# A change to a kernel

A Trainium2 kernel in raw Bass. Each change is traced through the code before it is run; then its result is given, and at the end why.

## The inputs

From the reference program:

~~~python
kernel_name = 'mk_flamingo_gated_d2_seqx_r8_045f1e'
~~~

The reference program's inputs, by name, type and shape:

~~~text
x: float32 [4, 256, 256]
ctx_1024: float32 [4, 1601, 128]
g_xattn: float32 [2]
g_ffn: float32 [2]
L0_xattn_Wq: float32 [256, 256]
L0_xattn_bq: float32 [256]
L0_xattn_Wk: float32 [128, 256]
L0_xattn_bk: float32 [256]
L0_xattn_Wv: float32 [128, 256]
L0_xattn_bv: float32 [256]
L0_xattn_Wkv_dca: float32 [128, 512]
L0_xattn_bkv_dca: float32 [512]
L0_xattn_qn_w: float32 [16]
L0_xattn_qn_b: float32 [16]
L0_xattn_kn_w: float32 [16]
L0_xattn_kn_b: float32 [16]
L0_xattn_kn_dca_w: float32 [16]
L0_xattn_kn_dca_b: float32 [16]
L0_xattn_Wo: float32 [256, 256]
L0_xattn_bo: float32 [256]
L0_ffn_gate_w: float32 [256, 32]
L0_ffn_w_gate: float32 [32, 256, 96]
L0_ffn_w_up: float32 [32, 256, 96]
L0_ffn_w_down: float32 [32, 96, 256]
L1_xattn_Wq: float32 [256, 2048]
L1_xattn_Wk: float32 [128, 2048]
L1_xattn_Wv: float32 [128, 2048]
L1_xattn_Wo: float32 [2048, 256]
L1_xattn_gq: float32 [128]
L1_xattn_gk: float32 [128]
L1_ffn_Wr: float32 [64, 256]
L1_ffn_router_bias: float32 [64]
L1_ffn_affinity: float32 [64, 4]
L1_ffn_te_W1: float32 [128, 256]
L1_ffn_te_b1: float32 [128]
L1_ffn_te_W2: float32 [4, 128]
L1_ffn_te_b2: float32 [4]
L1_ffn_Wg: float32 [64, 256, 64]
L1_ffn_Wu: float32 [64, 256, 64]
L1_ffn_Wd: float32 [64, 64, 256]
L1_ffn_Sg: float32 [2, 256, 256]
L1_ffn_Su: float32 [2, 256, 256]
L1_ffn_Sd: float32 [2, 256, 256]
~~~

## The kernel

This version passes the check below. Parts that the changes do not touch are left out, as marked.

~~~python
from contextlib import ExitStack
import numpy as np
import concourse.bass as bass
from concourse import mybir
F32 = mybir.dt.float32
F32R = mybir.dt.float32r
BF16 = mybir.dt.bfloat16
ALU = mybir.AluOpType
ACT = mybir.ActivationFunctionType
AX = mybir.AxisListType.X
P = 128
B, SQ, D = 4, 256, 256
KV, C = 1601, 128
NT = B * SQ // P
KD = D // P
# ... lines 16 to 21 stand in the diff
KREST = KMAIN - P * (KT - 1)
DROW = P // 2
KC = P * (KT - 1)
HG = 4
NG = H0 // HG
SCALE0 = D0 ** -0.5
E0, I0, TOP0 = 32, 96, 8
U0 = E0 * I0 // P
PIECES0 = (((0, 0, 96, 0), (1, 0, 32, 96)), ((1, 32, 64, 0), (2, 0, 64, 64)), ((2, 64, 32, 0), (3, 0, 96, 32)))
CAP = 2 * (B * SQ * TOP0 // E0)
# ... lines 32 to 41 left out
E1, F1, TOP1, ND = 64, 64, 4, 4
NSH = 2
TOPS = 8
# ... lines 45 to 49 left out
def primed(count):
    return count + PRIME
class Steps:
    def __init__(self, eng, sem):
        self.eng, self.sem, self.n, self.i, self.per = eng, sem, 0, None, 0
    def did(self, ins):
        ins.then_inc(self.sem, 1)
        self.n += 1
    def wait(self):
        self.eng.wait_ge(self.sem, self.n if self.i is None else self.i * self.per + self.n)
    def do(self, ins):
        self.did(ins)
        self.wait()
    def enter(self, i, per):
        self.i, self.per, self.first = i, per, self.n
# ... lines 65 to 73 left out
def visit_work(b, v):
    more = b + 1 < B
    first = {0: ("keys", b, 1, 0), 1: ("keys", b, 1, 1), 2: ("keys", b, 1, 2), 3: ("keys", b, 1, 3)}
    second = {2: ("query", b, 1), 7: ("sums", b, 0), 8: ("query", b, 2), 13: ("sums", b, 1), 14: ("query", b, 3),
# ... lines 78 to 83 stand in the diff
        second.update({20: ("keys", b + 1, 0, 1), 21: ("keys", b + 1, 0, 2)})
    return first.get(v), second.get(v)
# ... lines 86 to 94 left out
MISC = misc_numbers()
def program(nc, a, out, stages=4):
    ctx = ExitStack()
    with ctx:
        def sem(name):
            return ctx.enter_context(nc.semaphore(name))
        def sb(name, shape, dt=F32, scope=ctx):
            return scope.enter_context(nc.sbuf_tensor("s_" + name, shape, dt))
        ps = ctx.enter_context(nc.psum_tensor("ps", [P, 8, 512], F32))
        x = sb("x", [P, NT, D])
        xn = sb("xn", [P, NT, D])
        xnT = sb("xnT", [P, KD, NT * P])
        ident = sb("ident", [P, P])
        ones = sb("ones", [P, 8])
        tg = sb("tg", [P, 4])
        bn = sb("bn", [P, NT, 6])
# ... lines 111 to 116 stand in the diff
        wdca0 = sb("wdca0", [P, 2 * D], scope=sa)
        wo0 = sb("wo0", [P, KD, D], scope=sa)
        bq0 = sb("bq0", [P, D], scope=sa)
        bkv0 = sb("bkv0", [P, 2, 2 * D], scope=sa)
        bo0 = sb("bo0", [P, D], scope=sa)
# ... lines 122 to 127 left out
        kx = sb("kx", [P, KT, H0, D0], scope=sa)
# ... lines 129 to 141 left out
        tri = sb("tri", [P, P], BF16)
        onesb = sb("onesb", [P, P], BF16)
        g1 = sb("g1", [P, 4])
        g1r = sb("g1r", [P, 3, D1])
        zb = sb("zb", [P, HALF], BF16)
# ... lines 147 to 153 stand in the diff
        te1 = sb("te1", [P, KD, P], scope=sc)
        teb1 = sb("teb1", [P, 1], scope=sc)
# ... lines 156 to 161 left out
        rl = sb("rl", [P, NT, E1 + TOPS - TOP1], scope=sc)
        rr = sb("rr", [P, NT, E1 + TOPS - TOP1], scope=sc)
        re = sb("re", [P, NT, E1], scope=sc)
        rw = sb("rw", [P, NT, E1], scope=sc)
        m8 = sb("m8", [P, NT, TOPS], scope=sc)
        rsm = sb("rsm", [P, 6, NT], scope=sc)
        selb = sb("selb", [P, NT, E0], BF16, scope=sc)
        pre = sb("pre", [P, NT, E0], BF16, scope=sc)
# ... lines 170 to 173 left out
        xT = sb("xT", [P, 2, KD, NT * P], F32R, scope=sc)
# ... lines 175 to 189 left out
        rq1 = sb("rq1", [P, 2, H1], scope=se)
# ... lines 191 to 209 left out
        w0s = nc.dram_tensor("w0s", (E0, NT * P), F32, kind="Internal").ap()
        w1s = nc.dram_tensor("w1s", (E1, NT * P), F32, kind="Internal").ap()
        wvT1 = wkv1[:, 0:H1 * C].rearrange("p (h c) -> p h c", h=H1)
        wo1 = wkv1[:, H1 * C:].rearrange("p (h n) -> p h n", h=H1)
        S = {n: sem(n) for n in (
            "x_loaded gates_loaded w0_loaded small0_loaded ctxT0_loaded "
            "router_loaded w1_loaded ctx1_loaded0 ctx1_loaded1 stored "
            "consts_made ident_made dve_steps act_steps pool_steps tanh_made "
            "ln_var ln_std ln_done ln_turned xnT_act xnT_dve "
# ... lines 219 to 225 stand in the diff
            "m1_made m1_read bound1_ready "
            "k1_made k1_squared k1_reduced k1_var k1_std rk1_ready sums_zeroed q1_scale wk_hi wk_lo ctxT_hi ctxT_lo ctx_kept "
            "q1_made q1_read q1_var q1_std q1_normed q1_turned q1T_ready qq_made qq_hi qq_read "
            "scores1 probs1 p_hi p_hid p_lo ctx_low pv1 summed o1_read den_made den_read y1_made y1_added").split()}
# ... lines 230 to 245 stand in the diff
                if q0 is None:
# ... lines 247 to 262 left out
        def slot_free(eng, b, hp, t):
            old, back = (t - 4, 0) if 4 <= t < KT - 1 else (t + 8, 1) if t < 4 else (t, 1)
            eng.wait_ge(s.summed, primed(at((KT - 1) * 8 * b, hp, KT - 1, max(old, 1) - (KT - 1) * back)))
            if old in SPLIT1:
                eng.wait_ge(s.p_lo, primed(at(len(SPLIT1) * 8 * b, hp, len(SPLIT1), SPLIT1.index(old) + 1 - len(SPLIT1) * back)))
            else:
                eng.wait_ge(s.pv1, primed(at(KT * 8 * b, hp, KT, old + 1 - KT * back)))
        def pair_free(eng, b, hp, t):
            n = SPLIT1.index(t) - RING1
            old, back = (SPLIT1[n], 0) if n >= 0 else (SPLIT1[n + len(SPLIT1)], 1)
# ... lines 273 to 288 stand in the diff
        def pe_zero(pe):
# ... lines 290 to 293 left out
        def pe_up(pe, u0, i, j, loaded):
            slot, half = j // 2 % 2, j % 2
            n = slice(half * HALF, (half + 1) * HALF)
            if half == 0:
                pe.wait_ge(s.w_split, loaded)
            for g in range(2):
                if g == 0:
                    pe.wait_ge(s.silu_made, at(u0, i, 4, j))
                else:
                    pe.wait_ge(s.h_made, primed(at(u0, i, 4, j)))
                ops = [(k, w, x_) for k in range(KD) for w, x_ in PRODUCT]
                for c, (k, w, x_) in enumerate(ops):
                    ins = nc.tensor.matmul(ps[:, 4 + g, :], wgus[:, slot, w, g, k, :], xT[:, x_, k, n],
                                           start=c == 0, stop=c == len(ops) - 1)
                ins.then_inc(s.u_made if g else s.g_made, 1)
# ... lines 309 to 326 left out
        MISCBANK, SUMBANK = 7, 6
# ... lines 328 to 348 left out
        def _(sp):
# ... lines 350 to 363 left out
            for j, (name, row, first) in enumerate((("qnw", 0, 0), ("qnw", 1, 0), ("knwb", 0, 0), ("knwb", 1, 0))):
                sp.dma_start(wcol[:, j:j + 1], a[name][0, row, first:first + P].rearrange("(p o) -> p o", o=1)).then_inc(s.kcol_loaded, 16)
# ... lines 366 to 369 left out
            for dst, src in ((bnd[:], a["bnd"]), (bo0[:], a["bo0"]),
# ... lines 371 to 376 stand in the diff
                    for g in (2 * half, 2 * half + 1):
# ... lines 378 to 401 left out
            def shares0(i, m, free):
                slot, w = m % 2, s.bslot1 if m % 2 else s.bslot0
                if free is not None:
                    sp.wait_ge(s.h1_made, primed(free))
# ... lines 406 to 436 stand in the diff
                    unit0(i, m, i * 6 + (m - 1))
                    shares0(i, m, i * 12 + (2 * m - 2))
# ... lines 439 to 476 left out
            def shares1(e, slot, free):
                w = s.bslot1 if slot else s.bslot0
                sp.wait_ge(s.h1_made, primed(free))
                for j in range(2):
                    sp.dma_start(wB[j * F1:(j + 1) * F1, slot, :], w1s[bass.ds(e * 2 + j, 1), :].to_broadcast([F1, NT * P])).then_inc(w, 16)
            for j in range(2 * NSH):
# ... lines 483 to 489 stand in the diff
                for slot in range(2):
# ... lines 491 to 494 left out
        def _(pool):
            me = Steps(pool, s.pool_steps)
            g_ = nc.gpsimd
            me.do(g_.memset(ident[:], 0.0))
            g_.affine_select(out=ident[:], in_=ident[:], compare_op=ALU.not_equal, fill=1.0, base=0,
                             pattern=[[-1, P]], channel_multiplier=1).then_inc(s.ident_made, 1)
# ... lines 501 to 505 left out
            for j in range(2):
# ... lines 507 to 510 left out
                me.do(g_.affine_select(out=vg[DROW:DROW + 32, j, KT, :], in_=vg[DROW:DROW + 32, j, KT, :], compare_op=ALU.is_gt, fill=0.0,
                                       base=DCA, pattern=[[0, H0 * (D0 + 1) + D0 - 1]], channel_multiplier=-1))
            pool.sem_inc(s.vg_ones, 1)
            pool.wait_ge(s.q0_read, 4)
            for b in range(B):
# ... lines 516 to 518 left out
                if b:
                    pool.wait_ge(s.misc_made, MISC["query", b - 1, NG - 1] + 1)
                pairs = qn[:, TB * b:TB * b + TB].rearrange("p t (n h) d -> p (t n) (h d)", h=2)
                g_.tensor_copy(qd[:], pairs.unsqueeze(2).to_broadcast([P, TB * H0 // 2, COPIES, 2 * D0])).then_inc(s.q_scaled, 1)
                r = s1[:, 0:KT * H0].rearrange("p (t h) -> p t h", h=H0)
                for g in (2, 3):
# ... lines 525 to 539 stand in the diff
                pool.wait_ge(s.wslot1 if slot else s.wslot0, loaded)
# ... lines 541 to 550 left out
                g_.tensor_tensor(ds[1], d, ds[0].bitcast(F32), ALU.subtract).then_inc(s.wd_split, 1)
            if stages < 2:
# ... lines 553 to 560 stand in the diff
                    split_weights(slot, i * 96 + 96, i * 4 + (2 * slot - 2), i * 4 + (2 * slot - 1))
# ... lines 562 to 565 left out
            g_.tensor_tensor(wk1[:, 1, :], stage[:, 0:H1 * D1], wk1[:, 0, :].bitcast(F32), ALU.subtract).then_inc(s.wk_lo, 1)
# ... lines 567 to 589 left out
        def _(act):
# ... lines 591 to 614 left out
            for c in range(4):
                m = MISC["keys", 0, 0, c]
                act.wait_ge(s.misc_made, m + 1)
                n, part = (HALF, 1) if c < 3 else (P, 2)
                for j in range(part):
                    cols = slice(j * n // part, (j + 1) * n // part)
                    ins = nc.scalar.activation(p0[:, c, cols], ps[:, misc_bank(m), cols], ACT.Identity,
# ... lines 622 to 627 stand in the diff
                    act.wait_ge(s.scores0, primed(n + 1))
                    act.wait_ge(s.pv0, primed(n - 3))
                    col = 26 if step % KT == KT - 1 else 24
                    nc.scalar.activation(p0[:, n % 4, :], ps[:, 2 * (n % 3):2 * (n % 3) + 2, :].rearrange("p a n -> p (a n)"),
                                         ACT.Exp, bias=bsm[:, col:col + 1], scale=SCALE0).then_inc(s.probs0, 1)
                    if b < B - 1:
                        if step in SQUARE:
# ... lines 635 to 651 stand in the diff
                return
# ... lines 653 to 662 stand in the diff
                nc.scalar.copy(ctxT1[:, 0, 0:KV], stage[:, 0:KV]).then_inc(s.ctxT_hi, 1)
# ... lines 664 to 666 left out
                nc.scalar.copy(ctx1[:, 0], st[:, 0:KT - 1, :]).then_inc(s.ctx_kept, 1)
# ... lines 668 to 701 left out
                with act.Fori(0, H1 // 2) as hp:
                    k = KT * 8 * b
                    for t in range(KT):
# ... lines 705 to 711 left out
                        if t in HI_ACT:
                            pair_free(act, b, hp, t)
                            act.wait_ge(s.probs1, primed(at(k, hp, KT, t + 1)))
                            nc.scalar.copy(ps1[:, SPLIT1.index(t) % RING1, 0, :], p1[:, SLOT1[t], :, :].rearrange("p a n -> p (a n)")).then_inc(s.p_hi, 1)
# ... lines 716 to 729 stand in the diff
                act_ffn(act, u0 + 8, i, range(4), u0)
            act_keep(act, 1)
        @block.tensor
        def _(pe):
            pe.wait_ge(s.ident_made, 1)
            def bank_free(m):
                pe.wait_ge(s.misc_read, primed(m - 3 if m <= MISC["query", 0, 0] else m))
            def project(b, t):
# ... lines 738 to 754 left out
            def turn_queries(b, g):
# ... lines 756 to 763 left out
            def turn_keys(b, half, c):
# ... lines 765 to 767 left out
                bank_free(m)
# ... lines 769 to 774 stand in the diff
                pe.wait_ge(s.o0_read, primed(b * NG + g + 1))
                bank_free(m)
                for k in range(4):
                    ins = nc.tensor.transpose(ps[:, MISCBANK, k * P:(k + 1) * P], oT0[:, k * P:(k + 1) * P], ident[:])
                ins.then_inc(s.misc_made, 1)
# ... lines 780 to 812 left out
            for c in range(4):
                turn_keys(0, 0, c)
            turn_queries(0, 0)
# ... lines 816 to 822 stand in the diff
            for n in range(3):
                scores_at(n)
            for b in range(B):
                for v, (step, tiles) in enumerate(VISITS):
                    n = b * STEPS0 + step
                    first, second = visit_work(b, v)
# ... lines 829 to 832 left out
                    if tiles == 3:
# ... lines 834 to 876 stand in the diff
                    if j < 3:
                        pe_up(pe, 0, i, j + 1, i * 2 + ((j + 1) // 2 + 1))
# ... lines 879 to 990 left out
                pair(H1 // 2 - 1, False)
# ... lines 992 to 998 stand in the diff
                                           start=k == 0, stop=k == KD - 1)
            ins.then_inc(s.logits_made, 1)
# ... lines 1001 to 1007 left out
            u0, first = 2 * U0, U0 + 2 * NSH
            def turn_dataset():
                pe.wait_ge(s.td_ready, 1)
                nc.tensor.transpose(ps[0:ND, 6, 0:B], td[:, 3, :], ident[0:B, 0:B]).then_inc(s.td_turned, 1)
            def affinities():
                pe.wait_ge(s.tdT_ready, 1)
                for b in range(B):
# ... lines 1015 to 1021 stand in the diff
            pe.wait_ge(s.xT_lo, 3)
            pe_up(pe, u0, None, 0, U0 + 1)
            pe.wait_ge(s.xT_lo, 4)
# ... lines 1025 to 1051 left out
        def _(dve):
            v = nc.vector
            me = Steps(dve, s.dve_steps)
            def statistics(tiles):
                for t in tiles:
                    me.did(v.bn_stats(bn[:, t, :], x[:, t, :]))
                me.wait()
                for t in tiles:
                    me.did(v.bn_aggr(mv[:, t, :], bn[:, t, :]))
# ... lines 1061 to 1078 stand in the diff
                m = MISC["proj", b, t]
                if b == 0 and t == 0:
                    dve.wait_ge(s.vg_ones, 1)
                    dve.wait_ge(s.w1_centered, 1)
                dve.wait_ge(s.misc_made, m + 1)
# ... lines 1084 to 1216 left out
            def read_sums(b, g):
                m = MISC["sums", b, g]
                dve.wait_ge(s.misc_made, m + 1)
                o = ps[:, MISCBANK, :].rearrange("p (n d) -> p n d", d=2 * D0)
                me.do(v.reciprocal(rd0[:], o[:, :, D0]))
                v.tensor_tensor(on0[:], o[:, :, 0:D0], bc(rd0[:], D0), ALU.mult).then_inc(s.misc_read, 1)
                dve.wait_ge(s.misc_read, primed(m + 1))
# ... lines 1224 to 1229 stand in the diff
                    take_turned(0)
# ... lines 1231 to 1251 left out
            for b in range(B):
# ... lines 1253 to 1260 left out
                for t in range(KT):
# ... lines 1262 to 1271 left out
                    if t == 9:
# ... lines 1273 to 1278 stand in the diff
                        sum_squares(b + 1, 1)
                if more:
# ... lines 1281 to 1289 left out
                if more:
# ... lines 1291 to 1293 left out
                    read_keys(b + 1, 0, 2)
# ... lines 1295 to 1305 stand in the diff
                if last:
                    ins.then_inc(s.x_updated, 1)
                    dve.wait_ge(s.x_updated, last)
                else:
# ... lines 1310 to 1325 stand in the diff
            def ffn(u0, i, halves, q0):
                for j in halves:
# ... lines 1328 to 1339 left out
                    v.tensor_tensor(hw[:, j % 2, :], sg[:] if q0 is None else hh[:], ps[:, 5, :], ALU.mult).then_inc(s.h_made, 1)
# ... lines 1341 to 1368 stand in the diff
            v.tensor_copy(yT[:, 0:2, :], ps[:, 0:2, :]).then_inc(s.yT_kept, 1)
# ... lines 1370 to 1466 left out
            update(acc1[:, 4:8, :].rearrange("p t n -> p (t n)"), 1, 1, 3)
# ... lines 1468 to 1476 stand in the diff
            me.do(v.tensor_tensor(td[:, 1, :], ps[0:B, 6, 0:ND], teb2[:], ALU.add))
            me.do(v.tensor_reduce(td[:, 2, 0:1], td[:, 1, :], AX, ALU.max))
            v.tensor_scalar(td[:, 0, :], td[:, 1, :], td[:, 2, 0:1], None, ALU.subtract).then_inc(s.tl_shifted, 1)
# ... lines 1480 to 1482 left out
            v.tensor_scalar(td[:, 3, :], td[:, 1, :], td[:, 2, 1:2], 0.5, ALU.mult, ALU.mult).then_inc(s.td_ready, 1)
            u0 = 2 * U0
# ... lines 1485 to 1491 stand in the diff
            me.do(v.tensor_tensor(rr[:, :, 0:E1].rearrange("p (b t) e -> p b t e", t=TB), rr[:, :, 0:E1].rearrange("p (b t) e -> p b t e", t=TB),
                                  ps[:, 6, 0:B * E1].rearrange("p (b e) -> p b e", b=B).unsqueeze(2).to_broadcast([P, B, TB, E1]), ALU.add))
# ... lines 1494 to 1500 stand in the diff
            for t in range(NT):
                me.did(v.max(m8[:, t, :], rl[:, t, 0:E1]))
            me.wait()
# ... lines 1504 to 1512 left out
            me.do(v.scalar_tensor_tensor(out=rsm[:, 2, :], in0=rsm[:, 3, :], scalar=1e-8, in1=rsm[:, 1, :],
                                         op0=ALU.mult, op1=ALU.add))
# ... lines 1515 to 1521 stand in the diff
            dve.wait_ge(s.down_done, primed(2 + 2 * U0 + 8 + E1 - 1))
# ... lines 1523 to 1577 left out
~~~

## The check

Each version is built for the chip and then run in the instruction-level simulator with its race detector on. The run must end, and the outputs must be finite and agree with the reference within bounds. A version can fail by a data race, a semaphore race, a deadlock, NaN or inf, wrong values, a read of memory that it has not written, or a refusal by the build. The simulator fills memory that was never written with NaN and refuses most reads of bytes that still belong to an earlier tile. The race detector takes semaphore waits and drains, with what follows from them, as order. Queue order serves between TensorE's matmuls and transposes, except in the row-tile case below; on another engine it does not order a compute instruction's write after an earlier compute instruction's read, whatever the distance. It also counts as data races, when nothing orders them, two engines on one PSUM bank and 32-partition quadrant, reads included; two matmuls from different row tiles of one tiling mode into one bank and quadrant; and two Pool instructions in which different Q7 cores both read or both write the same 16 partitions, the cores being counted from each operand's start partition. A wait on an engine's compute instruction covers its earlier compute instructions. Most reads of SBUF or PSUM bytes last written under another tensor's name are refused, padding included.

## Change 1, to the kernel above

~~~diff
--- before.py
+++ after.py
@@ -16,6 +16,9 @@
 TB = SQ // P
 KT = -(-KV // P)
 HALF = 512
+TURN_ACT = (0, 2, 5, 7, 9)
+TURN_DVE = (0, 2, 3, 5, 7)
+TURN_LN = (0, 1, 3, 4)
 H0, D0 = 16, 16
 DCA = 16
 KMAIN = KV - DCA
@@ -78,6 +81,8 @@
               19: ("sums", b, 2)}
     if b:
         second[0] = ("sums", b - 1, NG - 1)
+    if not more:
+        first.update({15: ("ctx", 0), 16: ("ctx", 1)})
     if more:
         first.update({4 + t: ("proj", b + 1, t) for t in range(KT)})
         first.update({20: ("keys", b + 1, 0, 0), 21: ("query", b + 1, 0), 22: ("keys", b + 1, 0, 3)})
@@ -111,6 +116,8 @@
         mv = sb("mv", [P, NT, 2])
         lnv = sb("lnv", [P, NT])
         lnr = sb("lnr", [P, NT])
+        gatew = sb("gatew", [P, KD, E0])
+        unit_rows = sb("unit_rows", [2, P])
         sa = ExitStack()
         wq0 = sb("wq0", [P, KD, D], scope=sa)
         wkv0 = sb("wkv0", [P, 2 * D], scope=sa)
@@ -147,7 +154,6 @@
         sc = ExitStack()
         wtf = sb("wtf", [E1, NT * P], scope=sc)
         wB = sb("wB", [P, 2, NT * P], scope=sc)
-        gatew = sb("gatew", [P, KD, E0], scope=sc)
         wr1 = sb("wr1", [P, KD, E1], scope=sc)
         rb1 = sb("rb1", [P, E1], scope=sc)
         aff1 = sb("aff1", [ND, E1], scope=sc)
@@ -219,7 +225,7 @@
             "kcol_loaded pad_zeroed vg_ones q0_made q0_read bound_sq bound_root bound0_ready "
             "wkv_loaded w0_centered w1_centered misc_made misc_read k_squared k_sq_read k_var k_std k_inverse k_scaled k_scaled_rest q_scaled qz_ready kst_ready "
             "kT_landed00 kT_landed01 kT_landed10 kT_landed11 kT_landed20 kT_landed21 kT_landed30 kT_landed31 wq_centered kf_made scores0 probs0 pv0 o0_read "
-            "ctx_made cx_turned cxT_act y0_made x_updated "
+            "ctx_made cx_turned cxT_act y0_made x_updated gate_loaded rows_made share_made "
             "logits_made aff_made r_shifted r_exp sel_ready pos_made w_ready w_turned wT_ready "
             "xm_ready te_made te_gelu tl_made tl_shifted tl_exp td_ready td_turned tdT_ready "
             "g_made u_made silu_made h1_made h_made hs_hi hs_lo down_done wslot0 wslot1 bslot0 bslot1 wT_stored yT_kept yT_act y_turned w_split wd_split xT_hi xT_lo "
@@ -230,16 +236,24 @@
         s = type("Sems", (), S)
         xf = a["x"].rearrange("b s d -> (b s) d").rearrange("(t p) d -> p t d", p=P)
         of = out.rearrange("b s d -> (b s) d").rearrange("(t p) d -> p t d", p=P)
+        def act_std(act, k, cols=slice(0, NT), half=0):
+            act.wait_ge(s.ln_var, TURN_LN[k] + half + 1)
+            nc.scalar.activation(lnr[:, cols], lnv[:, cols], ACT.Sqrt).then_inc(s.ln_std, 1)
+        def act_take(act, k, half, chunks=(0,)):
+            for c in chunks:
+                act.wait_ge(s.ln_turned, 16 * k + 8 * half + 4 * (c + 1))
+                nc.scalar.copy(xnT[:, c, half * HALF:(half + 1) * HALF], ps[:, 2 * half + c, :]).then_inc(s.xnT_act, 1)
         def act_turn(act, k):
-            act.wait_ge(s.ln_var, k + 1)
-            nc.scalar.activation(lnr[:], lnv[:], ACT.Sqrt).then_inc(s.ln_std, 1)
-            for j in range(2):
-                act.wait_ge(s.ln_turned, 16 * k + 8 * j + 4)
-                nc.scalar.copy(xnT[:, 0, j * HALF:(j + 1) * HALF], ps[:, 2 * j, :]).then_inc(s.xnT_act, 1)
-        def act_split(act, k):
-            for j in range(KD):
-                act.wait_ge(s.xnT_dve if j else s.xnT_act, 2 * (k + 1))
-                nc.scalar.copy(xT[:, 0, j, :], xnT[:, j, :]).then_inc(s.xT_hi, 1)
+            act_std(act, k)
+            for half in range(2):
+                act_take(act, k, half)
+        def turned(eng, k, half):
+            eng.wait_ge(s.xnT_act, TURN_ACT[k] + (half + 2 if k == 1 else half + 1))
+            eng.wait_ge(s.xnT_dve, TURN_DVE[k] + (half if k == 1 else half + 1))
+        def act_split(act, k, half):
+            turned(act, k, half)
+            n = slice(half * HALF, (half + 1) * HALF)
+            nc.scalar.copy(xT[:, 0, :, n], xnT[:, :, n]).then_inc(s.xT_hi, 1)
         def act_ffn(act, u0, i, halves, q0):
             for j in halves:
                 act.wait_ge(s.g_made, at(u0, i, 4, j + 1))
@@ -273,16 +287,18 @@
             eng.wait_ge(s.pv1, primed(at(KT * 8 * b, hp, KT, old + 1 - KT * back)))
         def rk_col(t, hp, j, r):
             return rk1[0:r, t, bass.ds(hp * 2 + j, 1)]
+        def pe_turn_half(pe, k, half):
+            pe.wait_ge(s.ln_done, NT * k + NT // 2 * (half + 1))
+            for c in range(KD):
+                for t in range(4):
+                    nc.tensor.transpose(ps[:, 2 * half + c, t * P:(t + 1) * P], xn[:, 4 * half + t, c * P:(c + 1) * P],
+                                        ident[:]).then_inc(s.ln_turned, 1)
         def pe_turn_start(pe, k):
-            for j in range(4):
-                pe.wait_ge(s.ln_done, NT * k + NT // 2 * (j // 2 + 1))
-                for t in range(4):
-                    tt = 4 * (j // 2) + t
-                    nc.tensor.transpose(ps[:, j, t * P:(t + 1) * P], xn[:, tt, (j % 2) * P:(j % 2 + 1) * P],
-                                        ident[:]).then_inc(s.ln_turned, 1)
+            for half in range(2):
+                pe_turn_half(pe, k, half)
         def pe_turn_end(pe, k):
-            pe.wait_ge(s.xnT_act, 2 * (k + 1))
-            pe.wait_ge(s.xnT_dve, 2 * (k + 1))
+            for half in range(2):
+                turned(pe, k, half)
         def pe_turn(pe, k):
             pe_turn_start(pe, k)
             pe_turn_end(pe, k)
@@ -371,6 +387,7 @@
                              (wo0[:], a["L0_xattn_Wo"].rearrange("(k p) n -> p k n", p=P))):
                 sp.dma_start(dst, src).then_inc(s.small0_loaded, 16)
             sp.dma_start(tg[:], a["gates"]).then_inc(s.gates_loaded, 16)
+            sp.dma_start(gatew[:], a["L0_ffn_gate_w"].rearrange("(k p) n -> p k n", p=P)).then_inc(s.gate_loaded, 16)
             def place_keys(b, half):
                 for part, cols in enumerate((slice(0, 8 * P), slice(8 * P, KT * P))):
                     sp.wait_ge(s.kst_ready, 4 * b + 2 * half + part + 1)
@@ -406,31 +423,30 @@
                 for de, c, n, r in PIECES0[m % 3]:
                     e = i * 8 + (m // 3 * 4 + de)
                     sp.dma_start(wB[r:r + n, slot, :], w0s[bass.ds(e, 1), :].to_broadcast([n, NT * P])).then_inc(w, 16)
-            def store_shares(dst, E, k):
-                sp.wait_ge(s.wT_ready, k)
+            def store_shares(dst, E, made, k):
+                sp.wait_ge(s.wT_ready, made)
                 sp.dma_start(dst, wtf[0:E, :]).then_inc(s.wT_stored, 16)
                 sp.wait_ge(s.wT_stored, 16 * k)
             def load_router():
-                for dst, src in ((gatew[:], a["L0_ffn_gate_w"].rearrange("(k p) n -> p k n", p=P)),
-                                 (wr1[:], a["WrT"].rearrange("(k p) n -> p k n", p=P)),
+                for dst, src in ((wr1[:], a["WrT"].rearrange("(k p) n -> p k n", p=P)),
                                  (rb1[:], a["rb1"]), (aff1[:], a["affT"]),
                                  (te1[:], a["te_W1T"].rearrange("(k p) n -> p k n", p=P)),
                                  (teb1[:], a["teb1"]), (te2[:], a["te_W2T"]), (teb2[:], a["teb2"])):
                     sp.dma_start(dst, src).then_inc(s.router_loaded, 16)
             if stages < 2:
                 return store(sp)
-            sp.wait_ge(s.x_updated, 1)
-            load_router()
+            sp.wait_ge(s.misc_made, MISC["keys", B - 1, 1, 3] + 1)
+            sp.wait_ge(s.q_scaled, B)
             unit0(0, 0, None)
             unit0(0, 1, None)
+            sp.wait_ge(s.y0_made, 1)
             for dst, src in ((stage[:, 0:H1 * D1], a["L1_xattn_Wk"]), (wvT1, a["WvT1"]),
                              (wo1, a["L1_xattn_Wo"].rearrange("(h d) n -> d h n", d=D1)),
                              (wkT1[:], a["WkT1"]),
                              (wq1[:], a["L1_xattn_Wq"].rearrange("(k p) n -> p k n", p=P)),
                              (g1[:, 0:2], a["g1"]), (g1r[:, 0:2, :], a["g1r"])):
                 sp.dma_start(dst, src).then_inc(s.w1_loaded, 16)
-            store_shares(w0s, E0, 1)
-            shares0(0, 0, None)
+            store_shares(w0s, E0, 2, 1)
             shares0(0, 1, None)
             with sp.Fori(0, U0 // 6 - 1) as i:
                 for m in range(2, 8):
@@ -483,7 +499,7 @@
                 shared(j, j % 2, None if j < 2 else U0 + j - 1)
             for r in range(2):
                 pair1(r, r, U0 + 2 * NSH + r - 1)
-            store_shares(w1s, E1, 2)
+            store_shares(w1s, E1, 3, 2)
             for r in range(2):
                 shares1(r, r, 2 * U0)
             with sp.Fori(1, E1 // 4) as i:
@@ -525,15 +541,21 @@
                     g_.tensor_tensor(group_of(kx, g), group_of(kx, g),
                                      r[:, :, g * HG:(g + 1) * HG].unsqueeze(3).to_broadcast([P, KT, HG, D0]),
                                      ALU.mult).then_inc(s.k_scaled_rest, 1)
-            pool.wait_ge(s.x_updated, 1)
+            me.do(g_.memset(unit_rows[:], 1.0))
+            edge = PIECES0[0][0][2]
+            me.do(g_.affine_select(out=unit_rows[:], in_=unit_rows[:], compare_op=ALU.is_gt, fill=0.0, base=edge,
+                                   pattern=[[-1, P]], channel_multiplier=2 * P))
+            g_.affine_select(out=unit_rows[:], in_=unit_rows[:], compare_op=ALU.is_gt, fill=0.0, base=2 * P - edge + 1,
+                             pattern=[[1, P]], channel_multiplier=-2 * P).then_inc(s.rows_made, 1)
+            pool.wait_ge(s.misc_made, MISC["keys", B - 1, 1, 3] + 1)
             me.do(g_.memset(tri[:], 1.0))
             g_.affine_select(out=tri[:], in_=tri[:], compare_op=ALU.is_gt, fill=0.0, base=0,
                              pattern=[[1, P]], channel_multiplier=-1).then_inc(s.consts_made, 1)
             g_.memset(onesb[:], 1.0).then_inc(s.consts_made, 1)
             g_.memset(zb[:], 0.0).then_inc(s.consts_made, 1)
             def stream_rest(k):
-                pool.wait_ge(s.xT_hi, KD * k)
                 for half in range(2):
+                    pool.wait_ge(s.xT_hi, 2 * (k - 1) + half + 1)
                     n = slice(half * HALF, (half + 1) * HALF)
                     g_.tensor_tensor(xT[:, 1, :, n], xnT[:, :, n], xT[:, 0, :, n].bitcast(F32), ALU.subtract).then_inc(s.xT_lo, 1)
             def split_weights(slot, loaded, upped, downed):
@@ -553,8 +575,7 @@
                 return
             for e in range(2):
                 split_weights(e, 96, None, None)
-                if e == 0:
-                    stream_rest(1)
+            stream_rest(1)
             with pool.Fori(1, U0 // 2) as i:
                 me.enter(i - 1, 4)
                 for slot in range(2):
@@ -622,6 +643,8 @@
                                                bias=wcol[:, 3 + 2 * j:4 + 2 * j], scale=wcol[:, 2 + 2 * j:3 + 2 * j])
                 ins.then_inc(s.kf_made, 1)
             act.wait_ge(s.bound0_ready, 1)
+            act.wait_ge(s.gates_loaded, 16)
+            nc.scalar.activation(tg[:], tg[:], ACT.Tanh).then_inc(s.tanh_made, 1)
             for b in range(B):
                 for step in range(STEPS0):
                     n = b * STEPS0 + step
@@ -635,17 +658,23 @@
                             square(b + 1, SQUARE.index(step))
                         if step == ROOT:
                             key_std(b + 1)
-            act.wait_ge(s.gates_loaded, 16)
-            nc.scalar.activation(tg[:], tg[:], ACT.Tanh).then_inc(s.tanh_made, 1)
-            act.wait_ge(s.cx_turned, 16)
-            for j in range(4):
-                nc.scalar.copy(xnT[:, j // 2, (j % 2) * HALF:(j % 2 + 1) * HALF], ps[:, j, :]).then_inc(s.cxT_act, 1)
-            if stages < 2:
-                return
-            act_turn(act, 1)
-            act_split(act, 1)
-            act.wait_ge(s.r_shifted, 1)
-            nc.scalar.activation(re[:, :, 0:E0], rl[:, :, 0:E0], ACT.Exp).then_inc(s.r_exp, 1)
+            for c in range(KD):
+                act.wait_ge(s.cx_turned, 4 * (c + 1))
+                nc.scalar.copy(xnT[:, c, HALF:2 * HALF], ps[:, 4 + c, :]).then_inc(s.cxT_act, 1)
+            def shares_exp(half):
+                act.wait_ge(s.r_shifted, half + 1)
+                tiles = slice(4 * half, 4 * half + 4)
+                nc.scalar.activation(re[:, tiles, 0:E0], rl[:, tiles, 0:E0], ACT.Exp).then_inc(s.r_exp, 1)
+            act_std(act, 1, slice(0, 4), 0)
+            act_take(act, 1, 0, (0, 1))
+            act_std(act, 1, slice(4, 8), 1)
+            act_split(act, 1, 0)
+            shares_exp(0)
+            act_take(act, 1, 1)
+            act_split(act, 1, 1)
+            shares_exp(1)
+            act.wait_ge(s.w_turned, 1)
+            nc.scalar.copy(wtf[0:E0, 0:HALF], ps[0:E0, 6, :]).then_inc(s.wT_ready, 1)
             with act.Fori(0, U0 // 2) as i:
                 act_ffn(act, 0, i, range(4), 0)
             if stages < 3:
@@ -653,10 +682,14 @@
             act.wait_ge(s.w1_loaded, 16 * 7)
             nc.scalar.copy(wk1[:, 0, :], stage[:, 0:H1 * D1]).then_inc(s.wk_hi, 1)
             act_keep(act, 0)
+            nc.scalar.activation(rq1[0:1, 1, 0:1], ones[0:1, 0:1], ACT.Sqrt).then_inc(s.act_steps, 1)
             for j in range(8):
+                if j == 5:
+                    act_std(act, 2)
                 act.wait_ge(s.m1_made, j + 1)
                 nc.scalar.copy(m1[:, 2 * j:2 * j + 2, :].rearrange("p h n -> p (h n)"), ps[:, j % 4, :]).then_inc(s.m1_read, 1)
-            act_turn(act, 2)
+            for half in range(2):
+                act_take(act, 2, half)
             for b in range(B):
                 act.wait_ge(s.ctx1_loaded0, 16 * (b + 1))
                 act.wait_ge(s.scores1, primed(KT * 8 * b))
@@ -716,14 +749,15 @@
             if stages < 4:
                 return
             act_turn(act, 3)
-            act_split(act, 3)
+            act_split(act, 3, 0)
+            act_split(act, 3, 1)
             act.wait_ge(s.te_made, 1)
             nc.scalar.activation(h1t[:], ps[:, 6, 0:B], ACT.Gelu, bias=teb1[:, 0:1]).then_inc(s.te_gelu, 1)
             act.wait_ge(s.tl_shifted, 1)
             nc.scalar.activation(td[:, 1, :], td[:, 0, :], ACT.Exp).then_inc(s.tl_exp, 1)
             u0 = 2 * U0
             act_ffn(act, u0, None, range(3), None)
-            act.wait_ge(s.r_shifted, 2)
+            act.wait_ge(s.r_shifted, 3)
             nc.scalar.activation(re[:], rl[:, :, 0:E1], ACT.Exp).then_inc(s.r_exp, 1)
             act_ffn(act, u0, None, range(3, 8), None)
             with act.Fori(0, E1 // 4) as i:
@@ -769,6 +803,13 @@
                 for k in range(min(4, KT - 4 * c)):
                     ins = nc.tensor.transpose(ps[:, misc_bank(m), k * P:(k + 1) * P],
                                               kx[:, 4 * c + k, 8 * half:8 * half + 8, :].rearrange("p h d -> p (h d)"), ident[:])
+                ins.then_inc(s.misc_made, 1)
+            def turn_ctx(c):
+                m = MISC["ctx", c]
+                pe.wait_ge(s.ctx_made, NG * B // 2)
+                bank_free(m)
+                for t in range(4):
+                    ins = nc.tensor.transpose(ps[:, MISCBANK, t * P:(t + 1) * P], xn[:, t, c * P:(c + 1) * P], ident[:])
                 ins.then_inc(s.misc_made, 1)
             def turn_sums(b, g):
                 m = MISC["sums", b, g]
@@ -816,7 +857,7 @@
             pe.wait_ge(s.q0_read, 4)
             def prepare(work):
                 if work:
-                    {"keys": turn_keys, "query": turn_queries, "proj": project, "sums": turn_sums}[work[0]](*work[1:])
+                    {"keys": turn_keys, "query": turn_queries, "proj": project, "sums": turn_sums, "ctx": turn_ctx}[work[0]](*work[1:])
             def scores_at(n):
                 if n < B * STEPS0:
                     scores(n // STEPS0, n % STEPS0)
@@ -834,43 +875,59 @@
                         scores_at(n + 5)
                     for k in range(tiles):
                         values(b, step + k)
+            def project_out(tiles):
+                for t in tiles:
+                    for k in range(KD):
+                        ins = nc.tensor.matmul(ps[:, t // 2, (t % 2) * D:(t % 2 + 1) * D], xnT[:, k, t * P:(t + 1) * P],
+                                               wo0[:, k, :], start=k == 0, stop=k == KD - 1)
+                return ins
+            pe.wait_ge(s.small0_loaded, 16 * 3)
+            pe.wait_ge(s.misc_read, primed(MISC["ctx", 1] + 1))
+            project_out((0,))
             turn_sums(B - 1, NG - 1)
+            project_out((1,))
             pe.wait_ge(s.ctx_made, NG * B)
-            pe.wait_ge(s.small0_loaded, 16 * 3)
-            for j in range(4):
+            for c in range(KD):
                 for t in range(4):
-                    tt = 4 * (j % 2) + t
-                    nc.tensor.transpose(ps[:, j, t * P:(t + 1) * P], xn[:, tt, (j // 2) * P:(j // 2 + 1) * P],
-                                        ident[:]).then_inc(s.cx_turned, 1)
-            pe.wait_ge(s.cxT_act, 4)
-            for t in range(NT):
-                for k in range(KD):
-                    ins = nc.tensor.matmul(ps[:, t // 2, (t % 2) * D:(t % 2 + 1) * D], xnT[:, k, t * P:(t + 1) * P],
-                                           wo0[:, k, :], start=k == 0, stop=k == KD - 1)
-            ins.then_inc(s.y0_made, 1)
-            if stages < 2:
-                return
-            pe_turn(pe, 1)
-            pe.wait_ge(s.router_loaded, 16 * 8)
-            for t in range(NT):
-                for k in range(KD):
-                    ins = nc.tensor.matmul(ps[:, 7, t * E0:(t + 1) * E0], xnT[:, k, t * P:(t + 1) * P], gatew[:, k, :],
-                                           start=k == 0, stop=k == KD - 1)
-            ins.then_inc(s.logits_made, 1)
-            pe.wait_ge(s.sel_ready, 1)
+                    nc.tensor.transpose(ps[:, 4 + c, t * P:(t + 1) * P], xn[:, 4 + t, c * P:(c + 1) * P], ident[:]).then_inc(s.cx_turned, 1)
+            project_out((2, 3)).then_inc(s.y0_made, 1)
+            pe.wait_ge(s.cxT_act, KD)
+            project_out(range(4, 8)).then_inc(s.y0_made, 1)
+            def gate_logits(half):
+                turned(pe, 1, half)
+                for t in range(4 * half, 4 * half + 4):
+                    for k in range(KD):
+                        ins = nc.tensor.matmul(ps[:, 7, t * E0:(t + 1) * E0], xnT[:, k, t * P:(t + 1) * P], gatew[:, k, :],
+                                               start=k == 0, stop=k == KD - 1)
+                ins.then_inc(s.logits_made, 1)
+            def positions(half):
+                pe.wait_ge(s.sel_ready, half + 1)
+                for t in range(4 * half, 4 * half + 4):
+                    nc.tensor.matmul(ps[:, 7, t * E0:(t + 1) * E0], tri[:], selb[:, t, :], start=True, stop=False)
+                    ins = nc.tensor.matmul(ps[:, 7, t * E0:(t + 1) * E0], onesb[:], pre[:, t, :], start=False, stop=True)
+                ins.then_inc(s.pos_made, 1)
+            pe.wait_ge(s.gate_loaded, 16)
+            pe_turn_half(pe, 1, 0)
+            gate_logits(0)
+            pe_turn_half(pe, 1, 1)
+            gate_logits(1)
             pe.wait_ge(s.consts_made, 3)
-            for t in range(NT):
-                nc.tensor.matmul(ps[:, 7, t * E0:(t + 1) * E0], tri[:], selb[:, t, :], start=True, stop=False)
-                ins = nc.tensor.matmul(ps[:, 7, t * E0:(t + 1) * E0], onesb[:], pre[:, t, :], start=False, stop=True)
-            ins.then_inc(s.pos_made, 1)
-            pe.wait_ge(s.w_ready, 1)
-            for t in range(NT):
-                ins = nc.tensor.transpose(ps[0:E0, 4 + t // 4, (t % 4) * P:(t % 4 + 1) * P], rw[:, t, 0:E0], ident[:])
-            ins.then_inc(s.w_turned, 1)
-            pe.wait_ge(s.wT_ready, 1)
+            positions(0)
             pe_zero(pe)
+            pe.wait_ge(s.xT_lo, 1)
+            pe_up(pe, 0, 0, 0, 1)
+            positions(1)
+            for half in range(2):
+                pe.wait_ge(s.w_ready, half + 1)
+                for t in range(4 * half, 4 * half + 4):
+                    ins = nc.tensor.transpose(ps[0:E0, 6 + half, (t % 4) * P:(t % 4 + 1) * P], rw[:, t, 0:E0], ident[:])
+                ins.then_inc(s.w_turned, 1)
+            pe.wait_ge(s.wT_ready, 2)
+            pe.wait_ge(s.rows_made, 1)
+            for half in range(2):
+                nc.tensor.matmul(ps[:, 6 + half, :], unit_rows[:], wtf[0:2, half * HALF:(half + 1) * HALF],
+                                 start=True, stop=True).then_inc(s.share_made, 1)
             pe.wait_ge(s.xT_lo, 2)
-            pe_up(pe, 0, 0, 0, 1)
             last = U0 // 2 - 1
             with pe.Fori(0, last) as i:
                 for j in range(4):
@@ -992,7 +1049,7 @@
             if stages < 4:
                 return
             pe_turn(pe, 3)
-            pe.wait_ge(s.router_loaded, 16 * 16)
+            pe.wait_ge(s.router_loaded, 16 * 7)
             for t in range(NT):
                 for k in range(KD):
                     ins = nc.tensor.matmul(ps[:, 7, t * E1:(t + 1) * E1], xnT[:, k, t * P:(t + 1) * P], wr1[:, k, :],
@@ -1015,7 +1072,7 @@
                     ins = nc.tensor.matmul(ps[:, 6, b * E1:(b + 1) * E1], tdT[:, b, :], aff1[:], start=True, stop=True)
                 ins.then_inc(s.aff_made, 1)
             def turn_shares():
-                pe.wait_ge(s.w_ready, 2)
+                pe.wait_ge(s.w_ready, 3)
                 for t in range(NT):
                     ins = nc.tensor.transpose(ps[0:E1, 6 + t // 4, (t % 4) * P:(t % 4 + 1) * P], rw[:, t, :], ident[:])
                 ins.then_inc(s.w_turned, 1)
@@ -1061,18 +1118,21 @@
             def norm(k):
                 normalize(k)
                 take_turned(k)
-            def normalize(k):
+            def normalize(k, tiles=range(NT), half=0):
                 me.wait()
-                v.tensor_scalar(lnv[:], mv[:, :, 1], 1e-5, None, ALU.add).then_inc(s.ln_var, 1)
-                dve.wait_ge(s.ln_std, k + 1)
-                me.do(v.reciprocal(lnv[:], lnr[:]))
-                for t in range(NT):
+                cols = slice(tiles[0], tiles[-1] + 1)
+                v.tensor_scalar(lnv[:, cols], mv[:, cols, 1], 1e-5, None, ALU.add).then_inc(s.ln_var, 1)
+                dve.wait_ge(s.ln_std, TURN_LN[k] + half + 1)
+                me.do(v.reciprocal(lnv[:, cols], lnr[:, cols]))
+                for t in tiles:
                     v.tensor_scalar(xn[:, t, :], x[:, t, :], mv[:, t, 0:1], lnv[:, t:t + 1],
                                     ALU.subtract, ALU.mult).then_inc(s.ln_done, 1)
+            def take_half(k, j):
+                dve.wait_ge(s.ln_turned, 16 * k + 8 * (j + 1))
+                v.tensor_copy(xnT[:, 1, j * HALF:(j + 1) * HALF], ps[:, 2 * j + 1, :]).then_inc(s.xnT_dve, 1)
             def take_turned(k):
                 for j in range(2):
-                    dve.wait_ge(s.ln_turned, 16 * k + 8 * (j + 1))
-                    v.tensor_copy(xnT[:, 1, j * HALF:(j + 1) * HALF], ps[:, 2 * j + 1, :]).then_inc(s.xnT_dve, 1)
+                    take_half(k, j)
             def bc(ap, n):
                 return ap.unsqueeze(2).to_broadcast([ap.shape[0], ap.shape[1], n])
             def read_projected(b, t):
@@ -1224,6 +1284,14 @@
                 v.tensor_tensor(xn[:, TB * b:TB * b + TB, g * HG * D0:(g + 1) * HG * D0].rearrange("p t (h d) -> p t h d", d=D0),
                                 on0[:, 0:2 * HG, :].rearrange("p (t h) d -> p t h d", t=TB),
                                 on0[:, 2 * HG:4 * HG, :].rearrange("p (t h) d -> p t h d", t=TB), ALU.add).then_inc(s.ctx_made, 1)
+            def take_ctx(c):
+                m = MISC["ctx", c]
+                dve.wait_ge(s.misc_made, m + 1)
+                v.tensor_copy(xnT[:, c, 0:HALF], ps[:, MISCBANK, :]).then_inc(s.misc_read, 1)
+            def add_bias():
+                dve.wait_ge(s.tanh_made, 1)
+                me.do(v.scalar_tensor_tensor(out=x[:], in0=bo0[:].unsqueeze(1).to_broadcast([P, NT, D]), scalar=tg[:, 0:1], in1=x[:],
+                                             op0=ALU.mult, op1=ALU.add))
             for t in range(KT):
                 read_projected(0, t)
                 if t == 5:
@@ -1273,6 +1341,10 @@
                         read_sums(b, 1)
                     if t == 10:
                         read_queries(b, 3)
+                    if not more and t == 6:
+                        add_bias()
+                    if not more and t >= 11:
+                        take_ctx(t - 11)
                     if more and t == 5:
                         sum_squares(b + 1, 0)
                     if more and t == 9:
@@ -1295,11 +1367,6 @@
                     read_keys(b + 1, 0, 3)
                 keep_sums(b, 3)
             read_sums(B - 1, 3)
-            dve.wait_ge(s.y0_made, 1)
-            ks = kx[:].rearrange("p t h d -> p (t h d)")[:, 0:NT * D]
-            me.do(v.tensor_tensor(ks.rearrange("p (t n) -> p t n", t=NT), ps[:, 0:4, :].rearrange("p a (b n) -> p (a b) n", b=2),
-                                  bo0[:].unsqueeze(1).to_broadcast([P, NT, D]), ALU.add))
-            dve.wait_ge(s.tanh_made, 1)
             def update(src, gate, half, last):
                 xs = x[:, half * 4:half * 4 + 4, :].rearrange("p t n -> p (t n)")
                 ins = v.scalar_tensor_tensor(out=xs, in0=src, scalar=tg[:, gate:gate + 1], in1=xs, op0=ALU.mult, op1=ALU.add)
@@ -1310,16 +1377,9 @@
                     me.do(ins)
                 statistics(range(half * 4, half * 4 + 4))
             for half in range(2):
-                update(ks[:, half * 4 * D:(half + 1) * 4 * D], 0, half, half)
-            if stages < 2:
-                return
-            def shifted(E, k):
-                dve.wait_ge(s.logits_made, k)
-                lg = ps[:, 7, 0:NT * E].rearrange("p (t e) -> p t e", t=NT)
-                me.do(v.tensor_copy(rr[:, :, 0:E], lg))
-                me.do(v.tensor_reduce(rsm[:, 0, :], rr[:, :, 0:E], AX, ALU.max))
-                v.tensor_tensor(rl[:, :, 0:E], rr[:, :, 0:E], bc(rsm[:, 0, :], E), ALU.subtract).then_inc(s.r_shifted, 1)
-                dve.wait_ge(s.r_exp, k)
+                dve.wait_ge(s.y0_made, half + 1)
+                update(ps[:, 2 * half:2 * half + 2, :].rearrange("p a n -> p (a n)"), 0, half, half)
+                normalize(1, range(4 * half, 4 * half + 4), half)
             def keep_shares(E, k, bank):
                 dve.wait_ge(s.w_turned, k)
                 v.tensor_copy(wtf[0:E, :], ps[0:E, bank:bank + 2, :].rearrange("p a n -> p (a n)")).then_inc(s.wT_ready, 1)
@@ -1341,28 +1401,55 @@
                     dve.wait_ge(s.hs_hi, primed(at(u0, i, 4, j + 1)))
                     v.tensor_tensor(hs[:, j % 2, 1, :], hw[:, j % 2, :], hs[:, j % 2, 0, :].bitcast(F32),
                                     ALU.subtract).then_inc(s.hs_lo, 1)
-            norm(1)
-            shifted(E0, 1)
-            for t in range(NT):
-                me.did(v.max(m8[:, t, :], re[:, t, 0:E0]))
-            me.wait()
-            for t in range(NT):
-                me.did(v.match_replace(rr[:, t, 0:E0], m8[:, t, :], re[:, t, 0:E0], -1.0))
-            me.wait()
-            me.do(v.tensor_scalar(selb[:], rr[:, :, 0:E0], 0.0, None, ALU.is_lt))
-            me.do(v.tensor_scalar(pre[:, 0, :], selb[:, 0, :], 0.0, None, ALU.mult))
-            for t in range(1, NT):
-                me.do(v.tensor_tensor(pre[:, t, :], pre[:, t - 1, :], selb[:, t - 1, :], ALU.add))
-            v.tensor_tensor(rw[:, :, 0:E0], re[:, :, 0:E0], selb[:], ALU.mult).then_inc(s.sel_ready, 1)
-            dve.wait_ge(s.sel_ready, 1)
-            me.do(v.tensor_reduce(rsm[:, 1, :], rw[:, :, 0:E0], AX, ALU.add))
-            me.do(v.reciprocal(rsm[:, 2, :], rsm[:, 1, :]))
-            me.do(v.tensor_tensor(rw[:, :, 0:E0], rw[:, :, 0:E0], bc(rsm[:, 2, :], E0), ALU.mult))
-            dve.wait_ge(s.pos_made, 1)
-            wf = rw[:, :, 0:E0]
-            v.scalar_tensor_tensor(out=wf, in0=ps[:, 7, 0:NT * E0].rearrange("p (t e) -> p t e", t=NT), scalar=float(CAP),
-                                   in1=wf, op0=ALU.is_lt, op1=ALU.mult).then_inc(s.w_ready, 1)
-            keep_shares(E0, 1, 4)
+            def gates(half):
+                tiles = slice(4 * half, 4 * half + 4)
+                dve.wait_ge(s.logits_made, half + 1)
+                lg = ps[:, 7, 4 * half * E0:4 * (half + 1) * E0].rearrange("p (t e) -> p t e", t=4)
+                me.do(v.tensor_copy(rr[:, tiles, 0:E0], lg))
+                me.do(v.tensor_reduce(rsm[:, 0, tiles], rr[:, tiles, 0:E0], AX, ALU.max))
+                v.tensor_tensor(rl[:, tiles, 0:E0], rr[:, tiles, 0:E0], bc(rsm[:, 0, tiles], E0), ALU.subtract).then_inc(s.r_shifted, 1)
+            def select(half):
+                tiles = range(4 * half, 4 * half + 4)
+                cols = slice(tiles[0], tiles[-1] + 1)
+                dve.wait_ge(s.r_exp, half + 1)
+                for t in tiles:
+                    me.did(v.max(m8[:, t, :], re[:, t, 0:E0]))
+                me.wait()
+                for t in tiles:
+                    me.did(v.match_replace(rr[:, t, 0:E0], m8[:, t, :], re[:, t, 0:E0], -1.0))
+                me.wait()
+                me.do(v.tensor_scalar(selb[:, cols, :], rr[:, cols, 0:E0], 0.0, None, ALU.is_lt))
+                if half == 0:
+                    me.do(v.tensor_scalar(pre[:, 0, :], selb[:, 0, :], 0.0, None, ALU.mult))
+                for t in tiles:
+                    if t:
+                        ins = v.tensor_tensor(pre[:, t, :], pre[:, t - 1, :], selb[:, t - 1, :], ALU.add)
+                        if t < tiles[-1]:
+                            me.do(ins)
+                ins.then_inc(s.sel_ready, 1)
+                me.do(v.tensor_tensor(rw[:, cols, 0:E0], re[:, cols, 0:E0], selb[:, cols, :], ALU.mult))
+                me.do(v.tensor_reduce(rsm[:, 1, cols], rw[:, cols, 0:E0], AX, ALU.add))
+                me.do(v.reciprocal(rsm[:, 2, cols], rsm[:, 1, cols]))
+                me.do(v.tensor_tensor(rw[:, cols, 0:E0], rw[:, cols, 0:E0], bc(rsm[:, 2, cols], E0), ALU.mult))
+            def admit(half):
+                cols = slice(4 * half, 4 * half + 4)
+                dve.wait_ge(s.sel_ready, half + 1)
+                dve.wait_ge(s.pos_made, half + 1)
+                wf = rw[:, cols, 0:E0]
+                v.scalar_tensor_tensor(out=wf, in0=ps[:, 7, 4 * half * E0:4 * (half + 1) * E0].rearrange("p (t e) -> p t e", t=4),
+                                       scalar=float(CAP), in1=wf, op0=ALU.is_lt, op1=ALU.mult).then_inc(s.w_ready, 1)
+            gates(0)
+            take_half(1, 1)
+            select(0)
+            gates(1)
+            admit(0)
+            select(1)
+            admit(1)
+            dve.wait_ge(s.w_turned, 2)
+            v.tensor_copy(wtf[0:E0, HALF:2 * HALF], ps[0:E0, 7, :]).then_inc(s.wT_ready, 1)
+            for half in range(2):
+                dve.wait_ge(s.share_made, half + 1)
+                v.tensor_copy(wB[:, 0, half * HALF:(half + 1) * HALF], ps[:, 6 + half, :]).then_inc(s.bslot0, 16)
             with dve.Fori(0, U0 // 2) as i:
                 ffn(0, i, range(4), 0)
             dve.wait_ge(s.down_done, primed(2 * U0))
@@ -1468,9 +1555,9 @@
             if stages < 4:
                 return
             norm(3)
-            dve.wait_ge(s.xnT_act, 8)
-            dve.wait_ge(s.xnT_dve, 8)
-            dve.wait_ge(s.router_loaded, 16 * 16)
+            for half in range(2):
+                turned(dve, 3, half)
+            dve.wait_ge(s.router_loaded, 16 * 7)
             me.do(v.tensor_reduce(xm[:], xnT[:].rearrange("p k (b n) -> p (k b) n", b=B), AX, ALU.add))
             v.tensor_scalar(xm[:], xm[:], 1.0 / SQ, None, ALU.mult).then_inc(s.xm_ready, 1)
             dve.wait_ge(s.tl_made, 1)
@@ -1485,7 +1572,7 @@
             ffn(u0, None, (0,), None)
             dve.wait_ge(s.td_turned, 1)
             v.tensor_copy(tdT[:], bc(ps[0:ND, 6, 0:B], P)).then_inc(s.tdT_ready, 1)
-            dve.wait_ge(s.logits_made, 2)
+            dve.wait_ge(s.logits_made, 3)
             me.do(v.tensor_copy(rr[:, :, 0:E1], ps[:, 7, :].rearrange("p (t e) -> p t e", t=NT)))
             ffn(u0, None, (1,), None)
             dve.wait_ge(s.aff_made, 1)
@@ -1494,7 +1581,7 @@
             me.do(v.tensor_reduce(rsm[:, 0, :], rr[:, :, 0:E1], AX, ALU.max))
             v.tensor_tensor(rl[:, :, 0:E1], rr[:, :, 0:E1], bc(rsm[:, 0, :], E1), ALU.subtract).then_inc(s.r_shifted, 1)
             ffn(u0, None, (2,), None)
-            dve.wait_ge(s.r_exp, 2)
+            dve.wait_ge(s.r_exp, 3)
             me.did(v.tensor_reduce(rsm[:, 3, :], re[:], AX, ALU.add))
             me.did(v.tensor_tensor(rl[:, :, 0:E1], rr[:, :, 0:E1], rb1[:].unsqueeze(1).to_broadcast([P, NT, E1]), ALU.add))
             me.do(v.memset(rl[:, :, E1:E1 + TOPS - TOP1], -FAR))
@@ -1515,7 +1602,7 @@
             me.do(v.reciprocal(rsm[:, 4, :], rsm[:, 2, :]))
             v.tensor_tensor(rw[:], rw[:], bc(rsm[:, 4, :], E1), ALU.mult).then_inc(s.w_ready, 1)
             ffn(u0, None, (5,), None)
-            keep_shares(E1, 2, 6)
+            keep_shares(E1, 3, 6)
             ffn(u0, None, (6, 7), None)
             with dve.Fori(0, E1 // 4) as i:
                 ffn(u0 + 8, i, range(4), u0)
~~~

### Trace

**1. The hunks, in order.**
- Constants `TURN_ACT`, `TURN_DVE` and `TURN_LN` are added.
- `visit_work` gains `("ctx", 0)` and `("ctx", 1)` at visits 15 and 16 of the last batch.
- `gatew` leaves scope `sc`, and `unit_rows` [2, 128] is new.
- Semaphores `gate_loaded`, `rows_made` and `share_made` are new.
- `act_std`, `act_take`, `turned` and `act_split` are per half, and so is `pe_turn_half` (banks 2*half + c).
- SP loads `gatew` early. It starts units after the last keys transpose and the w1 set after `y0_made` 1. `store_shares` takes a `made` count.
- Pool builds `unit_rows`, writes `tri`, `onesb` and `zb` earlier, and runs `stream_rest` per half.
- ACT does the tanh early and handles exp, takes and splits per half. It copies half of `wtf` from bank 6.
- PE adds `turn_ctx` (bank 7), `project_out` (banks 0-3), `gate_logits` and `positions` (bank 7), share turns (banks 6, 7) and the `unit_rows` matmuls (banks 6, 7).
- DVE adds `take_ctx`, `add_bias`, `gates`, `select`, `admit` and `wB` written from PSUM.
- Late counts change: `router_loaded` 7, `logits_made` 3, `r_exp` 3, `w_ready` 3.

**2. Turn counts.** `ln_var` gets 1 for k=0, 2 for k=1, then 1 and 1. The waits `TURN_LN[k] + half + 1` give 1, then 2 and 3, then 4, then 5, which agree. `xnT_act` gets 2, then 2+1, 2, 2, for totals of 2, 5, 7, 9. For k=1, `half + 2` gives 4 and 5. `xnT_dve` gets 2, 1, 2, 2, and the k=1 waits are 2 and 3. For `ln_turned` at k=1, ACT waits 20 and 24, then 28, and DVE waits 32. PE emits 8 per half on top of 16. All are reachable.

**3. Does the misc order match?** PE order in the last batch is query 3 at visit 14, ctx at 15 and 16, and sums 2 at 19. DVE runs `read_queries(b, 3)` at t=10 and `take_ctx` at t=11 and 12, with sums 2 later. `turn_ctx` waits `ctx_made` 8, the products of batches 0 and 1, which are xn tiles 0 to 3. The lines of `misc_numbers` are left out. On the printed order the numbers agree.

**4. Projection banks.** `project_out((0,))` writes bank 0, which ACT read as scores. The last `values` calls need the last probabilities, though their waits are left out. `xnT[:, c, 0:HALF]` is ordered by `misc_read` of ctx 1. DVE reads banks 0-1 after `y0_made` 1, while PE writes banks 2-3. `pe_turn_half(pe, 1, 0)` rewrites banks 0-1 only after `ln_done` 12, which follows that read. The second half uses `y0_made` 2 and `ln_done` 16. Nothing collides here.

**5. `add_bias`.** It reads `bo0` and `tg` on DVE, and `tanh_made` orders `tg`. For `bo0`, the DVE wait on `small0_loaded` would stand in left-out lines around the bound, so this stays open. The sum x + g·bo, then + g·y, equals the old form.

**6. SP's early loads.** The w1 set now starts at `y0_made` 1, while `project_out(range(4, 8))` still reads `wo0`. Whether any target shares bytes with `wo0` depends on scope lines left out, so nothing is concluded from it.

**7. Bank 7: `gates(0)` against `gate_logits(1)`.** DVE reads `ps[:, 7, 0:128]` after `logits_made` 1. PE writes columns 128-255 of the same bank in `gate_logits(1)`. Before that comes `turned(pe, 1, 1)`, needing `xnT_dve` 3. That increment comes from `take_half(1, 1)`, issued after `gates(0)`, whose bank read was a `me.do` with its own wait. The pair is ordered.

**8. Bank 7: `gates(1)` against `positions(0)`.** DVE order is `gates(0)`, `take_half(1, 1)`, `select(0)`, `gates(1)`, `admit(0)`. In `select(0)`, the add of `pre[:, 3, :]` does `ins.then_inc(s.sel_ready, 1)`, giving 1. Four more DVE operations on `rw` and `rsm` follow. Then `gates(1)` waits `logits_made` 2 and runs `me.do(v.tensor_copy(rr[:, tiles, 0:E0], lg))` with lg = `ps[:, 7, 128:256]`.

PE order is `gate_logits(1)`, `pe.wait_ge(s.consts_made, 3)`, then `positions(0)`, which waits only `sel_ready` 1. It then writes `ps[:, 7, 0:128]` with eight matmuls over all 128 partitions.

Could something hold PE until the `gates(1)` read is done? `consts_made` comes from Pool, which at that point waited on `misc_made`. `sel_ready` 1 precedes the read in DVE order. `turned(pe, 1, 1)` rests on `take_half(1, 1)`, also earlier.

Could something hold DVE until `positions(0)` is done? `logits_made` 2 comes before those matmuls on PE, and `r_exp` 1 comes from ACT after `r_shifted` 1. The first `pos_made` wait is in `admit(0)`, after the read. Neither direction is ordered.

The columns are disjoint, but the Trainium skill's PSUM page says that a TensorE write and a VectorE read on one bank and quadrant collide even at disjoint columns, so the guard must go by bank. The replaced code read all the logits in `shifted`, before its single `sel_ready`, so it had no such pair.

**9. The rest of bank 7.** `positions(1)` waits `sel_ready` 2, issued after the `admit(0)` read, and a wait covers earlier DVE work. The share turn into bank 7 waits `w_ready` 2, after the `admit(1)` read. The `unit_rows` matmuls wait `wT_ready` 2, which needs both the ACT and the DVE copy. These hold.

**10. `unit_rows` values.** Row 0 is kept where 96 - c > 0, and row 1 always passes that select. The second select keeps row 0 always, and row 1 where 161 + c - 256 > 0, so c ≥ 96. Columns 0-95 take expert 0 and 96-127 expert 1, matching `PIECES0[0]`. The operands are [2, 128] and [2, 512] from partition 0, which is legal.

**11. Deadlock.** `gate_logits(1)` needs `take_half(1, 1)`, which needs `logits_made` 1 and `ln_turned` 32. Both are issued earlier on PE, so there is no cycle. `pe_up` needs `xT_lo` 1, from Pool after the two weight splits, which depend on SP loads that are not waiting for this PE point.

**12. Weighing.** The pair in step 8 has no ordering on any schedule, and the race detector counts one bank and quadrant regardless of columns. The doubts of steps 5 and 6 rest on unseen lines. The forecast is a data race on PSUM bank 7 between the DVE copy in `gates(1)` and the PE matmuls of `positions(0)`.

Verdict before the run: it fails with a data race (chance of passing: 5 in 100).

### Result

The version failed with a data race.

~~~text
PsumBankConflict: PSUM bank conflict (core 0): DVE READ(ps) and the earlier PE WRITE(ps) both use PSUM bank 7, partitions 0-31, and nothing orders them: the earlier instruction is PE instruction #1704 and engine DVE is only synchronized with PE instructions through #1696.
Prior Instruction I-6572 :  PE Matmult out=[dt.float32@ps_set+3680:[[4096, 128], [1, 32]]] in=[dt.bfloat16@s_pre_set+96:[[256, 128], [1, 32]], dt.bfloat16@s_onesb_set:[[128, 128], [1, 128]]] start_tensor_calc=False stop_tensor_calc=True tile_size=(128, 128) tile_position=(0, 0)  update:S[pos_made]++1
Current Instruction I-10835 : DVE TensorCopy wait:S[logits_made]>=2 out=[dt.float32@s_rr_set+272:[[544, 128], [68, 4], [1, 32]]] in=[dt.float32@ps_set+3712:[[4096, 128], [1, 128]]]  update:S[dve_steps]++1
Prior Instruction Traceback:
  File 
~~~

## Trying a fix

Step 8 found this fault: Matmult I-6572 is the last of `positions(0)` and TensorCopy I-10835 is the `logits_made` 2 copy in `gates(1)`, both on bank 7. PE must wait for that copy; `r_shifted` 2 follows it, leaving the DVE order unchanged.

~~~diff
--- before.py
+++ after.py
@@ -913,4 +913,5 @@
             gate_logits(1)
             pe.wait_ge(s.consts_made, 3)
+            pe.wait_ge(s.r_shifted, 2)
             positions(0)
             pe_zero(pe)
~~~

`r_shifted` 2 is issued after the bank 7 copy of `gates(1)` has completed, so the eight matmuls follow that read. `gates(1)` needs `logits_made` 2 and `r_exp` 1, neither of which depends on `positions(0)`, so the wait adds no cycle. The third increment comes far later on the same engine. The remaining risk is a fault hidden behind this one, in `bslot0`, the unit loads or lines left out. Chance of passing: 77 in 100.

The patched version passed the check.

The run confirms that waiting for `r_shifted` 2 orders the `gates(1)` copy before `positions(0)`, and no second fault appeared; the patched version was not run on a chip. The patch cures the fault. It gives up the overlap of `positions(0)` with the last steps of `select(0)` and with `gates(1)`, including a reduce and a subtract after the copy. Calling `gates(1)` ahead of `select(0)` is another place, untested.

## Why change 1 failed

The deciding rule is the check's: one bank and one 32-partition quadrant, whatever the columns. The Trainium skill's PSUM page gives it too. Before the change, `shifted` read all logits before the single `sel_ready`, which protected the bank.

A chip would be harmed when the two overlap: the page records `PSUM_COLLISION` and wrong read data for a TensorE write against a VectorE read. Not run on a chip.

The trace in hindsight. Step 8 decided it, and it holds: neither `sel_ready` 1 nor `pos_made` orders the pair. Steps 3, 4, 5 and 6 touched left-out lines: `misc_numbers`, the waits of `values`, the wait on `small0_loaded`, and the scopes near `wo0`. The failing run stops at bank 7. The patched version keeps those lines and passes, which settles them for the simulator only. The trace named no second fault.

To carry over. When a stage that uses one PSUM bank is split into halves, check each access of one half, read or write, against each access of the other half by a different engine, by bank and quadrant and not by column. A semaphore that the reading engine raises before the other half's read does not protect that read from a writer that waits only for it.
